# A change to a kernel

A Trainium2 kernel in Tile for eight cores. Each change is traced through the code before it is run; then its result is given, and at the end why.

## The inputs

From the reference program:

~~~python
kernel_name = 'mk_xattn_ffn_d1_seqx_r8_f5a9f1'
~~~

The reference program's inputs, by name, type and shape, before any split over the cores:

~~~text
x: bfloat16 [16, 256, 128]
ctx_1024: bfloat16 [16, 64, 128]
L0_xattn_Wk: bfloat16 [128, 128]
L0_xattn_Wv: bfloat16 [128, 128]
L0_xattn_bv: bfloat16 [128]
L0_xattn_Wq: bfloat16 [128, 128]
L0_xattn_bq: bfloat16 [128]
L0_xattn_Wo: bfloat16 [128, 128]
L0_xattn_bo: bfloat16 [128]
L0_ffn_Wr: bfloat16 [128, 8]
L0_ffn_br: bfloat16 [8]
L0_ffn_W1: bfloat16 [8, 128, 512]
L0_ffn_b1: bfloat16 [8, 512]
L0_ffn_g1: bfloat16 [8, 512]
L0_ffn_be1: bfloat16 [8, 512]
L0_ffn_W2: bfloat16 [8, 512, 128]
L0_ffn_b2: bfloat16 [8, 128]
L0_ffn_g2: bfloat16 [8, 128]
L0_ffn_be2: bfloat16 [8, 128]
~~~

## The kernel

This version passes the check below.

~~~python
import ml_dtypes
import numpy as np
from concourse import mybir
from concourse.libnrt import (
    PhysicalAddress,
    get_dma_mask_from_physical,
    logical_to_physical_core_id,
)
BF = mybir.dt.bfloat16
F16 = mybir.dt.float16
F32 = mybir.dt.float32
U32 = mybir.dt.uint32
AF = mybir.ActivationFunctionType
ALU = mybir.AluOpType
AX = mybir.AxisListType
ET = mybir.EngineType
EPS = 1e-5
CHIP = ("core_a", "core_b", "hbm")
def input_shard_spec():
    return {"x": (CHIP, None, None), "ctx_1024": (CHIP, None, None)}
def _route(arm, src_rank, dst_rank):
    base = arm.logical - arm.logical % 8
    s = logical_to_physical_core_id(base + src_rank, arm.node_id_4, trn_type="TRN2")
    d = logical_to_physical_core_id(base + dst_rank, arm.node_id_4, trn_type="TRN2")
    return PhysicalAddress.from_phys(d, node_id=arm.node_id_4), get_dma_mask_from_physical(s, d)
def kernel(tc, ins, outs):
    nc = tc.nc
    pe, act, dve, pool, sp = nc.tensor, nc.scalar, nc.vector, nc.gpsimd, nc.sync
    W = {k: ins["L0_ffn_" + k] for k in ("Wr", "br", "W1", "b1", "g1", "be1", "W2", "b2", "g2", "be2")}
    A = {k: ins["L0_xattn_" + k] for k in ("Wk", "Wv", "bv", "Wq", "bq", "Wo", "bo")}
    blob = np.zeros((128, 128 * 3 + 12), np.float32)
    eye = np.eye(128, dtype=np.float32)
    blob[:, 0:128] = eye
    blob[:, 128:256] = eye
    blob[127, 128:256] = -1.0
    blob[:, 255] = 0.0
    blob[0, 256 + 127] = 1.0
    for j in range(4):
        blob[j, 384 + j] = 1.0
        blob[j, 388 + j] = -1.0
        blob[4 + j, 388 + j] = 1.0
    cdram = nc.inline_tensor(blob.astype(ml_dtypes.bfloat16), name="consts_bf")
    sb_cm = tc.sbuf_pool(name="sb", bufs=1)
    wk_cm = tc.sbuf_pool(name="wk", bufs=2)
    ps_cm = tc.psum_pool(name="ps", bufs=1)
    with sb_cm as sb, wk_cm as wk, ps_cm as ps:
        def T(shape, dt, name):
            return sb.tile(shape, dt, name=name)
        def PS(tag, shape, dt, name):
            return ps.tile(shape, dt, name=name, tag=tag, bufs={"z": 3, "h": 2, "a": 1, "s": 1, "m": 1}[tag])
        C = T([128, 396], BF, "C")
        X = T([128, 2, 2, 128], BF, "X")
        CTX = T([128, 128], BF, "CTX")
        WK, WQ, WV, WO = (T([128, 128], BF, n) for n in ("WK", "WQ", "WV", "WO"))
        W1 = T([128, 8, 512], BF, "W1")
        W2 = T([128, 8, 4, 128], BF, "W2")
        W1p = T([128, 8, 512], BF, "W1p")
        W2p = T([128, 8, 4, 128], BF, "W2p")
        GBR = T([16, 512], BF, "GBR")
        BQ = T([128, 2], BF, "BQ")
        BO = T([1, 128], BF, "BO")
        BR = T([1, 8], BF, "BR")
        WR = T([128, 8], BF, "WR")
        G2R = T([12, 2, 128], BF, "G2R")
        FR = T([12, 2, 128], BF, "FR")
        B2R = T([8, 2, 128], BF, "B2R")
        ones = T([128, 128], BF, "ones")
        dve.memset(ones[:], 1.0)
        junk = T([128, 512], BF, "junk")
        dve.memset(junk[:], 0.0)
        IH = T([128, 128], F16, "IH")
        IB = T([128, 128], BF, "IB")
        sp.dma_start(out=X[:], in_=ins["x"][:, :, :].rearrange("b (p a) d -> p b a d", a=2))
        act.dma_start(out=WQ[:], in_=A["Wq"][:, :])
        sp.dma_start(out=WK[:], in_=A["Wk"][:, :])
        act.dma_start(out=BQ[:, 0:1], in_=A["bq"][:].rearrange("(p o) -> p o", o=1))
        act.dma_start(out=WO[:], in_=A["Wo"][:, :])
        act.preload_act_table_set("natural_log_exp_and_others")
        sp.dma_start(out=CTX[:], in_=ins["ctx_1024"][:, :, :].rearrange("b c d -> (b c) d"))
        sp.dma_start(out=WV[:], in_=A["Wv"][:, :])
        sp.dma_start(out=C[:], in_=cdram[:, :])
        pool.affine_select(out=IB[:], in_=ones[:], pattern=[[-1, 128]], compare_op=ALU.is_equal, fill=0.0, base=0, channel_multiplier=1)
        pool.affine_select(out=IH[:], in_=ones[:], pattern=[[-1, 128]], compare_op=ALU.is_equal, fill=0.0, base=0, channel_multiplier=1)
        pool.dma_start(out=BO[:], in_=A["bo"][:].rearrange("(o p) -> o p", o=1))
        pool.dma_start(out=BQ[:, 1:2], in_=A["bv"][:].rearrange("(p o) -> p o", o=1))
        pool.dma_start(out=GBR[0:8, :], in_=W["g1"][:, :])
        pool.dma_start(out=GBR[8:16, :], in_=W["be1"][:, :])
        pool.dma_start(out=W1p[127:128, :, :], in_=W["b1"][:, :].rearrange("(o e) f -> o e f", o=1))
        for e in range(0, 8, 2):
            sp.dma_start(out=W1[:, e:e + 2, :], in_=W["W1"][e:e + 2, :, :].rearrange("e d f -> d e f"))
            if e == 2:
                sp.dma_start(out=W2[:, 0:2], in_=W["W2"][0:2, :, :].rearrange("e (f c) d -> f e c d", c=4))
        for e in range(2, 8, 2):
            sp.dma_start(out=W2[:, e:e + 2], in_=W["W2"][e:e + 2, :, :].rearrange("e (f c) d -> f e c d", c=4))
        pool.dma_start(out=WR[:], in_=W["Wr"][:, :])
        pool.dma_start(out=BR[:], in_=W["br"][:].rearrange("(o p) -> o p", o=1))
        pool.memset(B2R[:], 0.0)
        pool.memset(G2R[:], 0.0)
        pool.memset(FR[:], 0.0)
        pool.dma_start(out=B2R[4:8], in_=W["b2"][:, :].rearrange("(g j) d -> j g d", g=2))
        pool.dma_start(out=G2R[0:4], in_=W["g2"][:, :].rearrange("(g j) d -> j g d", g=2))
        pool.dma_start(out=FR[4:8], in_=W["g2"][:, :].rearrange("(g j) d -> j g d", g=2))
        pool.dma_start(out=FR[8:12], in_=W["be2"][:, :].rearrange("(g j) d -> j g d", g=2))
        iota = T([128, 8], F32, "iota")
        pool.iota(iota[:], pattern=[[1, 8]], base=0, channel_multiplier=0, allow_small_or_imprecise_dtypes=True)
        eps1 = T([128, 1], F32, "eps1")
        dve.memset(eps1[:], EPS)
        xaT = T([128, 2, 256], F16, "xaT")
        dve.memset(xaT[:], 1.0)
        xnT = T([128, 4, 128], F16, "xnT")
        dve.memset(xnT[:], 1.0)
        VO = T([128, 2, 2, 128], F16, "VO")
        dve.memset(VO[:], 0.0)
        O512 = T([128, 1], BF, "O512")
        dve.memset(O512[:], 1.0 / 512)
        O128 = T([128, 1], BF, "O128")
        dve.memset(O128[:], 1.0 / 128)
        ONEH = T([1, 128], F16, "ONEH")
        dve.memset(ONEH[:], 1.0)
        jp = PS("z", [128, 512], F32, "jp")
        def warm(n, w=512):
            for _ in range(n):
                pe.matmul(jp[:, 0:w], lhsT=junk[:, 0:128], rhs=junk[:, 0:w], start=True, stop=True)
        XA = T([128, 4, 128], F16, "XA")
        XN = T([128, 4, 128], F16, "XN")
        st1 = T([128, 4, 6], F32, "st1")
        mv1 = T([128, 4, 2], F32, "mv1")
        lv1 = T([128, 4], F32, "lv1")
        rs1 = T([128, 4], F32, "rs1")
        P = T([128, 2, 2, 64], F16, "P")
        psm = T([128, 4], F32, "psm")
        nmx = T([128, 4], F32, "nmx")
        rinv = T([128, 4], F32, "rinv")
        PT = T([128, 2, 128], F16, "PT")
        X2 = T([128, 4, 128], F32, "X2")
        st2 = T([128, 4, 6], F32, "st2")
        mv2 = T([128, 4, 2], F32, "mv2")
        lv2s = T([128, 4], F32, "lv2s")
        rs2 = T([128, 4], F32, "rs2")
        def bn(b, src, st):
            for a in range(2):
                dve.bn_stats(st[:, 2 * b + a, :], src(2 * b + a))
        def ag(b, st, mv):
            for i in (2 * b, 2 * b + 1):
                dve.bn_aggr(mv[:, i, :], st[:, i, :])
        def rstd(b, mv, lv, rs):
            r = slice(2 * b, 2 * b + 2)
            act.activation(lv[:, r], mv[:, r, 1], AF.Ln, bias=eps1[:, 0:1])
            act.activation(rs[:, r], lv[:, r], AF.Exp, scale=-0.5)
        def norm(b, out, src, mv, rs):
            for i in (2 * b, 2 * b + 1):
                dve.tensor_scalar(out[:, i, :], src(i), mv[:, i, 0:1], rs[:, i:i + 1], op0=ALU.subtract, op1=ALU.mult)
        def turn(b, src, dst):
            tp = PS("h", [128, 2, 128], F16, "tp")
            for a in range(2):
                pe.transpose(tp[:, a, :], src[:, 2 * b + a, :], IH[:])
            return lambda: act.copy(dst, tp[0:127, :, :])
        xs = lambda i: X[:, i // 2, i % 2, :]
        x2s = lambda i: X2[:, i, :]
        W1P = {}
        def prep_w1(e, tag="z"):
            w1_p = PS(tag, [128, 512], F32, "w1_p")
            pe.matmul(w1_p[:], lhsT=C[:, 128:256], rhs=W1[:, e, :], start=True, stop=True)
            return lambda: act.copy(W1p[0:127, e, :], w1_p[0:127, :])
        GB = T([128, 8, 4, 2], BF, "GB")
        def prep_gb():
            gb_p = PS("m", [128, 4, 16], BF, "gb_p")
            for c in range(4):
                pe.transpose(gb_p[:, c, :], GBR[:, c::4], IB[0:16, 0:16])
            dve.tensor_copy(GB[:].rearrange("p e c s -> p c s e"), gb_p[:].rearrange("p c (s e) -> p c s e", s=2))
        def prep_w2(e):
            pool.tensor_tensor(W2p[:, e], W2[:, e], GB[:, e, :, 0:1].broadcast_to([128, 4, 128]), op=ALU.mult)
        CDB = T([8, 2, 4, 128], BF, "CDB")
        G2B = T([12, 2, 4, 128], BF, "G2B")
        CDP, CDRP = {}, {}
        def rows_a(g):
            CDP[g] = PS("a", [128, 4, 2], F32, "cd_p")
            for j in range(4):
                for c in range(4):
                    pe.matmul(CDP[g][:, j, :], lhsT=W2[:, 4 * g + j, c, :], rhs=GB[:, 4 * g + j, c, :], start=c == 0, stop=c == 3)
        def rows_b(g):
            CDc = T([128, 2, 4], BF, f"CDc{g}")
            dve.tensor_copy(CDc[:].rearrange("p s j -> p j s"), CDP[g][:])
            CDP[g] = CDc
        def rows_c(g):
            CDRP[g] = PS("a", [8, 128], BF, "cdr_p")
            pe.transpose(CDRP[g][:], CDP[g][:].rearrange("p s j -> p (s j)"), IB[:])
        def rows_d(g):
            CDR = T([8, 1, 128], BF, f"CDR{g}")
            dve.tensor_tensor(CDR[:, 0, :], CDRP[g][:], B2R[:, g, :], op=ALU.add)
            dve.tensor_tensor(CDB[:, g], CDR[:].broadcast_to([8, 4, 128]), C[0:8, 388:392].rearrange("p (j o) -> p j o", o=1).broadcast_to([8, 4, 128]), op=ALU.mult)
        def prep_g2(g):
            pool.tensor_tensor(G2B[:, g], G2R[:, g:g + 1, :].broadcast_to([12, 4, 128]), C[0:12, 384:388].rearrange("p (j o) -> p j o", o=1).broadcast_to([12, 4, 128]), op=ALU.mult)
        WRp = T([128, 8], F16, "WRp")
        def prep_wr():
            wr_p = PS("m", [128, 8], F32, "wr_p")
            pe.matmul(wr_p[:], lhsT=C[:, 128:256], rhs=WR[:], start=True, stop=False)
            pe.matmul(wr_p[:], lhsT=C[0:1, 256:384], rhs=BR[0:1, :], start=False, stop=True)
            dve.tensor_copy(WRp[:], wr_p[:])
        LG = T([128, 4, 8], F32, "LG")
        mx8 = T([128, 4, 8], F32, "mx8")
        ix8 = T([128, 4, 8], U32, "ix8")
        ixf = T([128, 4, 2], F32, "ixf")
        dl = T([128, 4], F32, "dl")
        ex = T([128, 4], F32, "ex")
        gk = T([128, 4, 2], F32, "gk")
        exq = T([128, 4], F32, "exq")
        geq = T([128, 4, 2, 8], F32, "geq")
        gate = T([128, 4, 8], F32, "gate")
        CM = [[T([128, 2, 12], BF, f"CM{b}{g}") for g in range(2)] for b in range(2)]
        def router_a(b):
            r = slice(2 * b, 2 * b + 2)
            lg_p = PS("m", [128, 2, 8], F32, "lg_p")
            for a in range(2):
                pe.matmul(lg_p[:, a, :], lhsT=xnT[:, 2 * b + a, :], rhs=WRp[:], start=True, stop=True)
            dve.tensor_copy(LG[:, r, :], lg_p[:])
            for i in (2 * b, 2 * b + 1):
                dve.max(mx8[:, i, :], LG[:, i, :])
            for i in (2 * b, 2 * b + 1):
                dve.max_index(ix8[:, i, :], mx8[:, i, :], LG[:, i, :])
            dve.tensor_tensor(dl[:, r], mx8[:, r, 1], mx8[:, r, 0], op=ALU.subtract)
            act.activation(ex[:, r], dl[:, r], AF.Exp)
            dve.tensor_copy(ixf[:, r, :], ix8[:, r, 0:2])
        def router_b(b):
            r = slice(2 * b, 2 * b + 2)
            dve.tensor_scalar(exq[:, r], ex[:, r], 1.0, None, op0=ALU.add)
            dve.reciprocal(gk[:, r, 0], exq[:, r])
            dve.tensor_tensor(gk[:, r, 1], gk[:, r, 0], ex[:, r], op=ALU.mult)
            for a in range(2):
                i = 2 * b + a
                for k in range(2):
                    dve.tensor_scalar(geq[:, i, k, :], iota[:], ixf[:, i, k:k + 1], gk[:, i, k:k + 1], op0=ALU.is_equal, op1=ALU.mult)
            dve.tensor_tensor(gate[:, r, :], geq[:, r, 0, :], geq[:, r, 1, :], op=ALU.add)
            for g in range(2):
                dve.tensor_copy(CM[b][g][:, :, 8:12], gate[:, r, 4 * g:4 * g + 4])
        OUT = T([128, 2, 2, 128], BF, "OUT")
        RCV = T([128, 7, 2, 256], BF, "RCV")
        H, HQ, Z, ST, ACC, WW, WWQ, VEE, R1, R2, S2, MSB, PR, GC = ({} for _ in range(14))
        def mm1(i, hc):
            b, e = i // 8, i % 8
            xr = xnT[:, 2 * b:2 * b + 2, :].rearrange("p a t -> p (a t)")
            if hc == 0:
                H[i] = wk.tile([128, 4, 256], BF, name="H", bufs=4)
                HQ[i] = wk.tile([128, 4, 256], BF, name="HQ", bufs=4)
            hp = PS("h", [128, 2, 256], F32, "hp")
            for k in range(2):
                pe.matmul(hp[:, k, :], lhsT=W1p[:, e, 2 * hc + k::4], rhs=xr, start=True, stop=True)
            act.activation(H[i][:, 2 * hc:2 * hc + 2, :], hp[:], AF.Relu)
        def sq(i, hc):
            hs = slice(2 * hc, 2 * hc + 2)
            eng = pool if hc == 0 and i >= 6 and i < 15 else dve
            eng.tensor_tensor(HQ[i][:, hs, :], H[i][:, hs, :], H[i][:, hs, :], op=ALU.mult)
        def mm2(i):
            g, j, e = i // 4, i % 4, i % 8
            if j % 2 == 0:
                Z[g, j // 2] = PS("z", [128, 2, 256], F32, "zt")
            z = Z[g, j // 2]
            for c in range(4):
                pe.matmul(z[:, j % 2, :], lhsT=W2p[:, e, c, :], rhs=H[i][:, c, :], start=c == 0 and j % 2 == 0, stop=False)
        def stat(i):
            g, j = i // 4, i % 4
            if j == 0:
                ST[g] = PS("s", [128, 2, 2, 4], F32, "st")
            for s, src in ((0, H[i]), (1, HQ[i])):
                for t in range(2):
                    for c in ((0, 1, 2, 3) if s == 0 else (2, 3, 0, 1)):
                        pe.matmul(ST[g][:, t, s, j:j + 1], lhsT=src[:, c, 128 * t:128 * t + 128], rhs=O512[:, 0:1], start=c == (0, 2)[s], stop=c == (3, 1)[s])
        def s1a(g):
            st = ST[g]
            MSB[g] = wk.tile([128, 2, 8], BF, name="MSb")
            msq = wk.tile([128, 2, 4], F32, name="msq")
            ve = wk.tile([128, 2, 4], F32, name="ve")
            lv = wk.tile([128, 2, 4], F32, name="lv")
            VEE[g] = wk.tile([128, 2, 4], F32, name="vee")
            m = wk.tile([128, 2, 4], F32, name="m")
            dve.tensor_copy(m[:], st[:, :, 0, :])
            dve.tensor_tensor(msq[:], m[:], m[:], op=ALU.mult)
            dve.scalar_tensor_tensor(ve[:], st[:, :, 1, :], EPS, msq[:], op0=ALU.add, op1=ALU.subtract)
            dve.tensor_scalar(ve[:], ve[:], EPS, None, op0=ALU.max)
            act.activation(lv[:], ve[:], AF.Ln)
            act.activation(MSB[g][:, :, 4:8], lv[:], AF.Exp, scale=0.5)
            dve.tensor_copy(MSB[g][:, :, 0:4], m[:])
            dve.tensor_scalar(VEE[g][:], ve[:], EPS, None, op0=ALU.mult)
        def s1b(g):
            r1_p = PS("m", [8, 2, 128], BF, "r1_p")
            for t in range(2):
                pe.transpose(r1_p[:, t, :], MSB[g][:, t, :], IB[:])
            R1[g] = wk.tile([8, 256], BF, name="R1")
            dve.tensor_copy(R1[g][:], r1_p[:].rearrange("p t d -> p (t d)"))
        def s2a(g, k):
            if k == 0:
                WW[g] = wk.tile([128, 4, 256], BF, name="WW")
                WWQ[g] = wk.tile([128, 4, 256], BF, name="WWQ")
            for j in (2 * k, 2 * k + 1):
                pe.matmul(Z[g, k][:, j % 2, :], lhsT=CDB[:, g % 2, j, :], rhs=R1[g][:], start=False, stop=j % 2 == 1)
            ks = slice(2 * k, 2 * k + 2)
            act.activation(WW[g][:, ks, :], Z[g, k][:], AF.Relu)
            dve.tensor_tensor(WWQ[g][:, ks, :], WW[g][:, ks, :], WW[g][:, ks, :], op=ALU.mult)
        def s2b(g):
            S2[g] = PS("m", [128, 2, 2, 4], F32, "s2")
            for j in range(4):
                for s, src in ((0, WW[g]), (1, WWQ[g])):
                    for t in range(2):
                        pe.matmul(S2[g][:, t, s, j:j + 1], lhsT=src[:, j, 128 * t:128 * t + 128], rhs=O128[:, 0:1], start=True, stop=True)
        LV2, MU2 = {}, {}
        def s2c(g):
            s2 = S2[g]
            msq2 = wk.tile([128, 2, 4], F32, name="msq2")
            v2 = wk.tile([128, 2, 4], F32, name="v2")
            LV2[g] = wk.tile([128, 2, 4], F32, name="lv2")
            MU2[g] = wk.tile([128, 2, 4], F32, name="mu2")
            dve.tensor_copy(MU2[g][:], s2[:, :, 0, :])
            dve.tensor_tensor(msq2[:], MU2[g][:], MU2[g][:], op=ALU.mult)
            dve.tensor_tensor(v2[:], s2[:, :, 1, :], msq2[:], op=ALU.subtract)
            dve.scalar_tensor_tensor(v2[:], v2[:], 0.0, VEE[g][:], op0=ALU.max, op1=ALU.add)
            act.activation(LV2[g][:], v2[:], AF.Ln)
            act.activation(LV2[g][:], LV2[g][:], AF.Exp, scale=-0.5)
        def s2d(g):
            b, gg = g // 2, g % 2
            cm = CM[b][gg]
            gsl = gate[:, 2 * b:2 * b + 2, 4 * gg:4 * gg + 4]
            dve.tensor_tensor(cm[:, :, 0:4], LV2[g][:], gsl, op=ALU.mult)
            dve.scalar_tensor_tensor(cm[:, :, 4:8], cm[:, :, 0:4], -1.0, MU2[g][:], op0=ALU.mult, op1=ALU.mult)
        def s2e(g):
            r2_p = PS("m", [12, 2, 128], BF, "r2_p")
            for t in range(2):
                pe.transpose(r2_p[:, t, :], CM[g // 2][g % 2][:, t, :], IB[:])
            R2[g] = wk.tile([12, 256], BF, name="R2")
            dve.tensor_copy(R2[g][:], r2_p[:].rearrange("p t d -> p (t d)"))
        def s3a(g, k, tag="m"):
            if k == 0:
                PR[g] = wk.tile([128, 4, 256], BF, name="PR")
            gc = PS(tag, [128, 2, 256], F32, "gc")
            for kk in range(2):
                pe.matmul(gc[:, kk, :], lhsT=G2B[:, g % 2, 2 * k + kk, :], rhs=R2[g][:], start=True, stop=True)
            ks = slice(2 * k, 2 * k + 2)
            dve.tensor_tensor(PR[g][:, ks, :], gc[:], WW[g][:, ks, :], op=ALU.mult)
        def s3b(g, k):
            gg, b = g % 2, g // 2
            if k == 0:
                if gg == 0:
                    ACC[b] = PS("a", [128, 2, 128], F32, "acc")
                for t in range(2):
                    pe.matmul(ACC[b][:, t, :], lhsT=R2[g][:, 128 * t:128 * t + 128], rhs=FR[:, gg, :], start=gg == 0 and t == 0, stop=False)
            for t in range(2):
                for j in (2 * k, 2 * k + 1):
                    pe.matmul(ACC[b][:, t, :], lhsT=PR[g][:, j, 128 * t:128 * t + 128], rhs=IB[:], start=False, stop=gg == 1 and j == 3 and t == 1)
            if gg == 1 and k == 1:
                dve.tensor_tensor(OUT[:, b], ACC[b][:], X2[:, 2 * b:2 * b + 2, :], op=ALU.add)
        def nmax(b, t_p):
            dve.tensor_reduce(nmx[:, 2 * b:2 * b + 2], t_p[:], axis=AX.X, op=ALU.max, negate=True)
        def expo(b, t_p):
            for a in range(2):
                i = 2 * b + a
                act.activation(P[:, b, a, :], t_p[:, a, :], AF.Exp, bias=nmx[:, i:i + 1], accum_out=psm[:, i:i + 1])
        def scores(b, tag):
            t_p = PS(tag, [128, 2, 64], F32, "t_p")
            for a in range(2):
                pe.matmul(t_p[:, a, :], lhsT=xaT[:, b, 128 * a:128 * a + 128], rhs=MQ[:, 64 * b:64 * b + 64], start=True, stop=True)
            return t_p
        def ptrans(b):
            pt_p = PS("h", [128, 128], F16, "pt_p")
            pe.transpose(pt_p[:], P[:, b].rearrange("p a k -> p (a k)"), IH[:])
            dve.tensor_copy(PT[:, b, :], pt_p[:])
            dve.reciprocal(rinv[:, 2 * b:2 * b + 2], psm[:, 2 * b:2 * b + 2])
        def attend(b):
            o_p = PS("s", [128, 2, 128], F32, "o_p")
            pe.matmul(o_p[:], lhsT=PT[:, b, :], rhs=VO[:, b], start=True, stop=True)
            for a in range(2):
                i = 2 * b + a
                dve.scalar_tensor_tensor(X2[:, i, :], o_p[:, a, :], rinv[:, i:i + 1], X[:, b, a, :], op0=ALU.mult, op1=ALU.add)
        with tc.manual_schedule(engines={ET.PE, ET.Activation, ET.DVE, ET.Pool}):
            warm(6)
            bn(0, xs, st1)
            ag(0, st1, mv1)
            rstd(0, mv1, lv1, rs1)
            WQC = T([128, 128], F16, "WQC")
            dve.tensor_tensor(WQC[:, 0:127], WQ[:, 0:127], WQ[:, 127:128].broadcast_to([128, 127]), op=ALU.subtract)
            dve.tensor_copy(WQC[:, 127:128], BQ[:, 0:1])
            bn(1, xs, st1)
            cT_p = PS("a", [128, 128], BF, "cT_p")
            pe.transpose(cT_p[:], CTX[:], IB[:])
            gt_p = PS("m", [128, 128], F32, "gt_p")
            pe.matmul(gt_p[:], lhsT=WK[:], rhs=WQC[:], start=True, stop=True)
            wo_p = PS("s", [128, 128], BF, "wo_p")
            pe.transpose(wo_p[:], WO[:], IB[:])
            cdup = T([128, 2, 2, 64], BF, "cdup")
            dve.tensor_copy(cdup[:], cT_p[:].rearrange("p (b o k) -> p b o k", b=2, o=1).broadcast_to([128, 2, 2, 64]))
            GT = T([128, 128], F16, "GT")
            act.mul(GT[:], gt_p[:], float(1.0 / np.sqrt(128.0)))
            woT = T([128, 128], BF, "woT")
            act.copy(woT[:], wo_p[:])
            norm(0, XA, xs, mv1, rs1)
            ag(1, st1, mv1)
            rstd(1, mv1, lv1, rs1)
            m_p = PS("m", [128, 128], F32, "m_p")
            pe.matmul(m_p[:], lhsT=GT[:], rhs=cdup[:, :, 0, :], start=True, stop=True)
            MQ = T([128, 128], F16, "MQ")
            dve.tensor_copy(MQ[:], m_p[:])
            x0 = turn(0, XA, xaT[0:127, 0, :].rearrange("p (a t) -> p a t", a=2))
            x0()
            hv_p = PS("m", [128, 128], F32, "hv_p")
            pe.matmul(hv_p[:], lhsT=WV[:], rhs=woT[:], start=True, stop=True)
            HV = T([128, 128], F16, "HV")
            act.copy(HV[:], hv_p[:])
            norm(1, XA, xs, mv1, rs1)
            t0 = scores(0, "s")
            nmax(0, t0)
            vo_p = PS("a", [128, 2, 128], F32, "vo_p")
            for b in range(2):
                pe.matmul(vo_p[:, b, :], lhsT=BQ[:, 1:2].broadcast_to([128, 128]), rhs=woT[:], start=True, stop=False)
                pe.matmul(vo_p[:, b, :], lhsT=ones[0:1, :], rhs=BO[0:1, :], start=False, stop=False)
                pe.matmul(vo_p[:, b, :], lhsT=cdup[:, b].rearrange("p a k -> p (a k)"), rhs=HV[:], start=False, stop=True)
            expo(0, t0)
            for a in range(2):
                act.copy(VO[64 * a:64 * a + 64, :, a, :], vo_p[64 * a:64 * a + 64, :, :])
            x1 = turn(1, XA, xaT[0:127, 1, :].rearrange("p (a t) -> p a t", a=2))
            x1()
            w0 = prep_w1(0)
            t1 = scores(1, "m")
            nmax(1, t1)
            w0()
            expo(1, t1)
            ptrans(0)
            w1 = prep_w1(1)
            attend(0)
            w1()
            bn(0, x2s, st2)
            ptrans(1)
            ag(0, st2, mv2)
            rstd(0, mv2, lv2s, rs2)
            w2 = prep_w1(2)
            attend(1)
            w2()
            norm(0, XN, x2s, mv2, rs2)
            bn(1, x2s, st2)
            ag(1, st2, mv2)
            rstd(1, mv2, lv2s, rs2)
            w3 = prep_w1(3)
            n0 = turn(0, XN, xnT[0:127, 0:2, :])
            n0()
            w3()
            prep_gb()
            prep_w2(0)
            prep_w2(1)
            norm(1, XN, x2s, mv2, rs2)
            for i in range(16):
                q, r = i // 4, i % 4
                if q >= 1 and r == 1:
                    s1a(q - 1)
                mm1(i, 0)
                sq(i, 0)
                mm1(i, 1)
                if i == 0:
                    n1 = turn(1, XN, xnT[0:127, 2:4, :])
                    n1()
                    prep_wr()
                if i < 4:
                    prep_w1(4 + i, "a")()
                if 2 <= i < 8:
                    prep_w2(i)
                if i in (6, 7):
                    prep_g2(i - 6)
                if i in (4, 6):
                    rows_c(i // 2 - 2)
                    rows_d(i // 2 - 2)
                if i in (1, 3):
                    router_a(i // 2)
                if i in (2, 4):
                    router_b(i // 2 - 1)
                if q >= 1 and r == 2:
                    s2a(q - 1, 0)
                if q >= 1 and r == 3:
                    s2a(q - 1, 1)
                if q >= 2 and r == 0:
                    s2b(q - 2)
                    s2c(q - 2)
                if q >= 2 and r == 1:
                    s3a(q - 2, 0)
                if q >= 2 and r == 2:
                    s3b(q - 2, 1)
                sq(i, 1)
                if q >= 2 and r == 0:
                    s2d(q - 2)
                if i >= 1:
                    mm2(i - 1)
                if q >= 2 and r == 1:
                    s3b(q - 2, 0)
                    s3a(q - 2, 1)
                if i >= 1:
                    stat(i - 1)
                if i in (3, 5):
                    rows_a(i // 2 - 1)
                    rows_b(i // 2 - 1)
                if q >= 1 and r == 1:
                    s1b(q - 1)
                if q >= 2 and r == 0:
                    s2e(q - 2)
            mm2(15)
            s2b(2)
            s2c(2)
            stat(15)
            s2d(2)
            s1a(3)
            s2e(2)
            s1b(3)
            s3a(2, 0)
            s2a(3, 0)
            s3b(2, 0)
            s2a(3, 1)
            s3a(2, 1)
            s2b(3)
            s2c(3)
            s3b(2, 1)
            s2d(3)
            s2e(3)
            s3a(3, 0)
            s3a(3, 1, "h")
            s3b(3, 0)
            s3b(3, 1)
        o = outs[0][:, :, :].rearrange("(r b) (p a) d -> p r b (a d)", b=2, a=2)
        n_in = None
        with tc.collective(replica_groups=[list(range(8))], shared_outs=[RCV[:]], sems=1) as cc:
            (recv,) = cc.sems
            for arm in tc.SwitchCoreId([ET.Pool, ET.SP], n=256):
                rank = arm.logical % 8
                if rank:
                    pa, mask = _route(arm, rank, 0)
                    cc.remote_dma(RCV[:, rank - 1], OUT[:].rearrange("p b a d -> p b (a d)"), remote_sem=recv, pid=pa.pnc, routing_id=pa.rid, dma_engine_mask=mask)
                else:
                    total = sum(_route(arm, r, 0)[1].bit_count() for r in range(1, 8))
                    cc.wait_entry_barrier(synchronizes=[RCV[:]])
                    cc.wait_inc(recv, total, acquire=[RCV[:]])
                    sp.dma_start(out=o[:, 0], in_=OUT[:].rearrange("p b a d -> p b (a d)"))
                    sp.dma_start(out=o[:, 1:8], in_=RCV[:])
~~~

## The check

Each version is built for the chip and then run in the instruction-level simulator with its race detector on. The run must end, and the outputs must be finite and agree with the reference within bounds. A version can fail by a data race, a semaphore race, a deadlock, NaN or inf, wrong values, a read of memory that it has not written, or a refusal by the build. The simulator fills memory that was never written with NaN and refuses most reads of bytes that still belong to an earlier tile. Tile gives a tile its slot at its first write; tiles of one tag take their slots in the order in which the code first writes them, while other ready work may be reordered; a deadlock over slots is found when the kernel is built. The race detector takes semaphore waits and drains, with what follows from them, as order. Queue order serves between TensorE's matmuls and transposes, except in the row-tile case below; on another engine it does not order a compute instruction's write after an earlier compute instruction's read, whatever the distance. It also counts as data races, when nothing orders them, two engines on one PSUM bank and 32-partition quadrant, reads included; two matmuls from different row tiles of one tiling mode into one bank and quadrant; and two Pool instructions in which different Q7 cores both read or both write the same 16 partitions, the cores being counted from each operand's start partition. A wait on an engine's compute instruction covers its earlier compute instructions. Most reads of SBUF or PSUM bytes last written under another tensor's name are refused, padding included.

## Change 1, to the kernel above

~~~diff
--- before.py
+++ after.py
@@ -49,6 +49,7 @@
         def PS(tag, shape, dt, name):
             return ps.tile(shape, dt, name=name, tag=tag, bufs={"z": 3, "h": 2, "a": 1, "s": 1, "m": 1}[tag])
         C = T([128, 396], BF, "C")
+        IB = C[:, 0:128]
         X = T([128, 2, 2, 128], BF, "X")
         CTX = T([128, 128], BF, "CTX")
         WK, WQ, WV, WO = (T([128, 128], BF, n) for n in ("WK", "WQ", "WV", "WO"))
@@ -69,18 +70,15 @@
         junk = T([128, 512], BF, "junk")
         dve.memset(junk[:], 0.0)
         IH = T([128, 128], F16, "IH")
-        IB = T([128, 128], BF, "IB")
         sp.dma_start(out=X[:], in_=ins["x"][:, :, :].rearrange("b (p a) d -> p b a d", a=2))
         act.dma_start(out=WQ[:], in_=A["Wq"][:, :])
-        sp.dma_start(out=WK[:], in_=A["Wk"][:, :])
-        act.dma_start(out=BQ[:, 0:1], in_=A["bq"][:].rearrange("(p o) -> p o", o=1))
-        act.dma_start(out=WO[:], in_=A["Wo"][:, :])
+        sp.dma_start(out=C[:], in_=cdram[:, :])
+        act.dma_start(out=WK[:], in_=A["Wk"][:, :])
         act.preload_act_table_set("natural_log_exp_and_others")
+        sp.dma_start(out=BQ[:, 0:1], in_=A["bq"][:].rearrange("(p o) -> p o", o=1))
         sp.dma_start(out=CTX[:], in_=ins["ctx_1024"][:, :, :].rearrange("b c d -> (b c) d"))
+        sp.dma_start(out=WO[:], in_=A["Wo"][:, :])
         sp.dma_start(out=WV[:], in_=A["Wv"][:, :])
-        sp.dma_start(out=C[:], in_=cdram[:, :])
-        pool.affine_select(out=IB[:], in_=ones[:], pattern=[[-1, 128]], compare_op=ALU.is_equal, fill=0.0, base=0, channel_multiplier=1)
-        pool.affine_select(out=IH[:], in_=ones[:], pattern=[[-1, 128]], compare_op=ALU.is_equal, fill=0.0, base=0, channel_multiplier=1)
         pool.dma_start(out=BO[:], in_=A["bo"][:].rearrange("(o p) -> o p", o=1))
         pool.dma_start(out=BQ[:, 1:2], in_=A["bv"][:].rearrange("(p o) -> p o", o=1))
         pool.dma_start(out=GBR[0:8, :], in_=W["g1"][:, :])
@@ -184,11 +182,11 @@
             CDP[g] = CDc
         def rows_c(g):
             CDRP[g] = PS("a", [8, 128], BF, "cdr_p")
-            pe.transpose(CDRP[g][:], CDP[g][:].rearrange("p s j -> p (s j)"), IB[:])
+            pe.transpose(CDRP[g][:], CDP[g][:].rearrange("p s j -> p (s j)"), IB)
         def rows_d(g):
             CDR = T([8, 1, 128], BF, f"CDR{g}")
             dve.tensor_tensor(CDR[:, 0, :], CDRP[g][:], B2R[:, g, :], op=ALU.add)
-            dve.tensor_tensor(CDB[:, g], CDR[:].broadcast_to([8, 4, 128]), C[0:8, 388:392].rearrange("p (j o) -> p j o", o=1).broadcast_to([8, 4, 128]), op=ALU.mult)
+            pool.tensor_tensor(CDB[:, g], CDR[:].broadcast_to([8, 4, 128]), C[0:8, 388:392].rearrange("p (j o) -> p j o", o=1).broadcast_to([8, 4, 128]), op=ALU.mult)
         def prep_g2(g):
             pool.tensor_tensor(G2B[:, g], G2R[:, g:g + 1, :].broadcast_to([12, 4, 128]), C[0:12, 384:388].rearrange("p (j o) -> p j o", o=1).broadcast_to([12, 4, 128]), op=ALU.mult)
         WRp = T([128, 8], F16, "WRp")
@@ -207,32 +205,36 @@
         exq = T([128, 4], F32, "exq")
         geq = T([128, 4, 2, 8], F32, "geq")
         gate = T([128, 4, 8], F32, "gate")
-        CM = [[T([128, 2, 12], BF, f"CM{b}{g}") for g in range(2)] for b in range(2)]
-        def router_a(b):
-            r = slice(2 * b, 2 * b + 2)
-            lg_p = PS("m", [128, 2, 8], F32, "lg_p")
-            for a in range(2):
-                pe.matmul(lg_p[:, a, :], lhsT=xnT[:, 2 * b + a, :], rhs=WRp[:], start=True, stop=True)
-            dve.tensor_copy(LG[:, r, :], lg_p[:])
-            for i in (2 * b, 2 * b + 1):
-                dve.max(mx8[:, i, :], LG[:, i, :])
-            for i in (2 * b, 2 * b + 1):
-                dve.max_index(ix8[:, i, :], mx8[:, i, :], LG[:, i, :])
-            dve.tensor_tensor(dl[:, r], mx8[:, r, 1], mx8[:, r, 0], op=ALU.subtract)
-            act.activation(ex[:, r], dl[:, r], AF.Exp)
-            dve.tensor_copy(ixf[:, r, :], ix8[:, r, 0:2])
-        def router_b(b):
-            r = slice(2 * b, 2 * b + 2)
-            dve.tensor_scalar(exq[:, r], ex[:, r], 1.0, None, op0=ALU.add)
-            dve.reciprocal(gk[:, r, 0], exq[:, r])
-            dve.tensor_tensor(gk[:, r, 1], gk[:, r, 0], ex[:, r], op=ALU.mult)
-            for a in range(2):
-                i = 2 * b + a
-                for k in range(2):
-                    dve.tensor_scalar(geq[:, i, k, :], iota[:], ixf[:, i, k:k + 1], gk[:, i, k:k + 1], op0=ALU.is_equal, op1=ALU.mult)
-            dve.tensor_tensor(gate[:, r, :], geq[:, r, 0, :], geq[:, r, 1, :], op=ALU.add)
-            for g in range(2):
-                dve.tensor_copy(CM[b][g][:, :, 8:12], gate[:, r, 4 * g:4 * g + 4])
+        CM = T([128, 2, 2, 2, 12], BF, "CM")
+        gte = T([128, 4, 2, 8], F32, "gte")
+        def router(part):
+            if part == 0:
+                lg_p = PS("m", [128, 4, 8], F32, "lg_p")
+                for i in range(4):
+                    pe.matmul(lg_p[:, i, :], lhsT=xnT[:, i, :], rhs=WRp[:], start=True, stop=True)
+                dve.tensor_copy(LG[:], lg_p[:])
+            elif part == 1:
+                for i in range(4):
+                    dve.max(mx8[:, i, :], LG[:, i, :])
+                for i in range(4):
+                    dve.max_index(ix8[:, i, :], mx8[:, i, :], LG[:, i, :])
+                dve.tensor_tensor(dl[:], mx8[:, :, 1], mx8[:, :, 0], op=ALU.subtract)
+                dve.tensor_copy(ixf[:], ix8[:, :, 0:2])
+                act.activation(ex[:], dl[:], AF.Exp)
+            elif part == 2:
+                dve.tensor_tensor(geq[:], iota[:].rearrange("p (a k e) -> p a k e", a=1, k=1).broadcast_to([128, 4, 2, 8]), ixf[:].rearrange("p a (k e) -> p a k e", e=1).broadcast_to([128, 4, 2, 8]), op=ALU.is_equal)
+                dve.tensor_scalar(exq[:], ex[:], 1.0, None, op0=ALU.add)
+            elif part == 3:
+                dve.reciprocal(gk[:, :, 0], exq[:])
+            elif part == 4:
+                dve.tensor_tensor(gk[:, :, 1], gk[:, :, 0], ex[:], op=ALU.mult)
+            elif part == 5:
+                dve.tensor_tensor(gte[:], geq[:], gk[:].rearrange("p a (k e) -> p a k e", e=1).broadcast_to([128, 4, 2, 8]), op=ALU.mult)
+            elif part == 6:
+                dve.tensor_tensor(gate[:], gte[:, :, 0, :], gte[:, :, 1, :], op=ALU.add)
+            else:
+                for g in range(2):
+                    dve.tensor_copy(CM[:, :, g, :, 8:12], gate[:, :, 4 * g:4 * g + 4].rearrange("p (b a) e -> p b a e", b=2))
         OUT = T([128, 2, 2, 128], BF, "OUT")
         RCV = T([128, 7, 2, 256], BF, "RCV")
         H, HQ, Z, ST, ACC, WW, WWQ, VEE, R1, R2, S2, MSB, PR, GC = ({} for _ in range(14))
@@ -284,7 +286,7 @@
         def s1b(g):
             r1_p = PS("m", [8, 2, 128], BF, "r1_p")
             for t in range(2):
-                pe.transpose(r1_p[:, t, :], MSB[g][:, t, :], IB[:])
+                pe.transpose(r1_p[:, t, :], MSB[g][:, t, :], IB)
             R1[g] = wk.tile([8, 256], BF, name="R1")
             dve.tensor_copy(R1[g][:], r1_p[:].rearrange("p t d -> p (t d)"))
         def s2a(g, k):
@@ -317,14 +319,14 @@
             act.activation(LV2[g][:], LV2[g][:], AF.Exp, scale=-0.5)
         def s2d(g):
             b, gg = g // 2, g % 2
-            cm = CM[b][gg]
+            cm = CM[:, b, gg]
             gsl = gate[:, 2 * b:2 * b + 2, 4 * gg:4 * gg + 4]
             dve.tensor_tensor(cm[:, :, 0:4], LV2[g][:], gsl, op=ALU.mult)
             dve.scalar_tensor_tensor(cm[:, :, 4:8], cm[:, :, 0:4], -1.0, MU2[g][:], op0=ALU.mult, op1=ALU.mult)
         def s2e(g):
             r2_p = PS("m", [12, 2, 128], BF, "r2_p")
             for t in range(2):
-                pe.transpose(r2_p[:, t, :], CM[g // 2][g % 2][:, t, :], IB[:])
+                pe.transpose(r2_p[:, t, :], CM[:, g // 2, g % 2, t, :], IB)
             R2[g] = wk.tile([12, 256], BF, name="R2")
             dve.tensor_copy(R2[g][:], r2_p[:].rearrange("p t d -> p (t d)"))
         def s3a(g, k, tag="m"):
@@ -344,7 +346,7 @@
                     pe.matmul(ACC[b][:, t, :], lhsT=R2[g][:, 128 * t:128 * t + 128], rhs=FR[:, gg, :], start=gg == 0 and t == 0, stop=False)
             for t in range(2):
                 for j in (2 * k, 2 * k + 1):
-                    pe.matmul(ACC[b][:, t, :], lhsT=PR[g][:, j, 128 * t:128 * t + 128], rhs=IB[:], start=False, stop=gg == 1 and j == 3 and t == 1)
+                    pe.matmul(ACC[b][:, t, :], lhsT=PR[g][:, j, 128 * t:128 * t + 128], rhs=IB, start=False, stop=gg == 1 and j == 3 and t == 1)
             if gg == 1 and k == 1:
                 dve.tensor_tensor(OUT[:, b], ACC[b][:], X2[:, 2 * b:2 * b + 2, :], op=ALU.add)
         def nmax(b, t_p):
@@ -377,35 +379,36 @@
             WQC = T([128, 128], F16, "WQC")
             dve.tensor_tensor(WQC[:, 0:127], WQ[:, 0:127], WQ[:, 127:128].broadcast_to([128, 127]), op=ALU.subtract)
             dve.tensor_copy(WQC[:, 127:128], BQ[:, 0:1])
-            bn(1, xs, st1)
-            cT_p = PS("a", [128, 128], BF, "cT_p")
-            pe.transpose(cT_p[:], CTX[:], IB[:])
+            dve.tensor_copy(IH[:], IB)
+            dve.bn_stats(st1[:, 2, :], X[:, 1, 0, :])
+            norm(0, XA, xs, mv1, rs1)
             gt_p = PS("m", [128, 128], F32, "gt_p")
             pe.matmul(gt_p[:], lhsT=WK[:], rhs=WQC[:], start=True, stop=True)
+            cT_p = PS("a", [128, 128], BF, "cT_p")
+            pe.transpose(cT_p[:], CTX[:], IB)
             wo_p = PS("s", [128, 128], BF, "wo_p")
-            pe.transpose(wo_p[:], WO[:], IB[:])
-            cdup = T([128, 2, 2, 64], BF, "cdup")
-            dve.tensor_copy(cdup[:], cT_p[:].rearrange("p (b o k) -> p b o k", b=2, o=1).broadcast_to([128, 2, 2, 64]))
+            pe.transpose(wo_p[:], WO[:], IB)
             GT = T([128, 128], F16, "GT")
             act.mul(GT[:], gt_p[:], float(1.0 / np.sqrt(128.0)))
+            cdup = T([128, 2, 2, 64], BF, "cdup")
+            act.copy(cdup[:], cT_p[:].rearrange("p (b o k) -> p b o k", b=2, o=1).broadcast_to([128, 2, 2, 64]))
             woT = T([128, 128], BF, "woT")
             act.copy(woT[:], wo_p[:])
-            norm(0, XA, xs, mv1, rs1)
-            ag(1, st1, mv1)
-            rstd(1, mv1, lv1, rs1)
             m_p = PS("m", [128, 128], F32, "m_p")
             pe.matmul(m_p[:], lhsT=GT[:], rhs=cdup[:, :, 0, :], start=True, stop=True)
+            x0 = turn(0, XA, xaT[0:127, 0, :].rearrange("p (a t) -> p a t", a=2))
+            dve.bn_stats(st1[:, 3, :], X[:, 1, 1, :])
             MQ = T([128, 128], F16, "MQ")
             dve.tensor_copy(MQ[:], m_p[:])
-            x0 = turn(0, XA, xaT[0:127, 0, :].rearrange("p (a t) -> p a t", a=2))
+            ag(1, st1, mv1)
             x0()
+            rstd(1, mv1, lv1, rs1)
+            t0 = scores(0, "s")
+            nmax(0, t0)
             hv_p = PS("m", [128, 128], F32, "hv_p")
             pe.matmul(hv_p[:], lhsT=WV[:], rhs=woT[:], start=True, stop=True)
             HV = T([128, 128], F16, "HV")
             act.copy(HV[:], hv_p[:])
-            norm(1, XA, xs, mv1, rs1)
-            t0 = scores(0, "s")
-            nmax(0, t0)
             vo_p = PS("a", [128, 2, 128], F32, "vo_p")
             for b in range(2):
                 pe.matmul(vo_p[:, b, :], lhsT=BQ[:, 1:2].broadcast_to([128, 128]), rhs=woT[:], start=True, stop=False)
@@ -414,104 +417,101 @@
             expo(0, t0)
             for a in range(2):
                 act.copy(VO[64 * a:64 * a + 64, :, a, :], vo_p[64 * a:64 * a + 64, :, :])
+            norm(1, XA, xs, mv1, rs1)
+            ptrans(0)
             x1 = turn(1, XA, xaT[0:127, 1, :].rearrange("p (a t) -> p a t", a=2))
+            w0 = prep_w1(0)
+            w0()
+            attend(0)
             x1()
-            w0 = prep_w1(0)
+            w1 = prep_w1(1)
+            w1()
+            bn(0, x2s, st2)
+            ag(0, st2, mv2)
+            rstd(0, mv2, lv2s, rs2)
             t1 = scores(1, "m")
             nmax(1, t1)
-            w0()
             expo(1, t1)
-            ptrans(0)
-            w1 = prep_w1(1)
-            attend(0)
-            w1()
-            bn(0, x2s, st2)
-            ptrans(1)
-            ag(0, st2, mv2)
-            rstd(0, mv2, lv2s, rs2)
-            w2 = prep_w1(2)
-            attend(1)
-            w2()
+            warm(3)
             norm(0, XN, x2s, mv2, rs2)
-            bn(1, x2s, st2)
-            ag(1, st2, mv2)
-            rstd(1, mv2, lv2s, rs2)
-            w3 = prep_w1(3)
             n0 = turn(0, XN, xnT[0:127, 0:2, :])
             n0()
-            w3()
+            w2 = prep_w1(2)
+            w2()
             prep_gb()
             prep_w2(0)
             prep_w2(1)
-            norm(1, XN, x2s, mv2, rs2)
-            for i in range(16):
+            warm(2)
+            for i in range(17):
                 q, r = i // 4, i % 4
                 if q >= 1 and r == 1:
                     s1a(q - 1)
-                mm1(i, 0)
-                sq(i, 0)
-                mm1(i, 1)
+                if i < 16:
+                    mm1(i, 0)
+                    sq(i, 0)
                 if i == 0:
+                    ptrans(1)
+                if i < 16:
+                    mm1(i, 1)
+                if i == 0:
+                    attend(1)
+                    bn(1, x2s, st2)
+                    ag(1, st2, mv2)
+                    rstd(1, mv2, lv2s, rs2)
+                if i == 1:
+                    norm(1, XN, x2s, mv2, rs2)
                     n1 = turn(1, XN, xnT[0:127, 2:4, :])
                     n1()
                     prep_wr()
-                if i < 4:
-                    prep_w1(4 + i, "a")()
+                if i < 5:
+                    prep_w1(3 + i, "a")()
                 if 2 <= i < 8:
                     prep_w2(i)
                 if i in (6, 7):
                     prep_g2(i - 6)
+                if i == 2:
+                    router(0)
+                for part in {3: (1,), 4: (2, 3), 5: (4, 5), 6: (6, 7)}.get(i, ()):
+                    router(part)
                 if i in (4, 6):
                     rows_c(i // 2 - 2)
                     rows_d(i // 2 - 2)
-                if i in (1, 3):
-                    router_a(i // 2)
-                if i in (2, 4):
-                    router_b(i // 2 - 1)
                 if q >= 1 and r == 2:
                     s2a(q - 1, 0)
                 if q >= 1 and r == 3:
+                    s2b(q - 1)
+                    s2c(q - 1)
+                if i < 16:
+                    sq(i, 1)
+                if q >= 1 and r == 2:
                     s2a(q - 1, 1)
                 if q >= 2 and r == 0:
-                    s2b(q - 2)
-                    s2c(q - 2)
-                if q >= 2 and r == 1:
-                    s3a(q - 2, 0)
-                if q >= 2 and r == 2:
-                    s3b(q - 2, 1)
-                sq(i, 1)
-                if q >= 2 and r == 0:
-                    s2d(q - 2)
+                    s2e(q - 2)
                 if i >= 1:
                     mm2(i - 1)
-                if q >= 2 and r == 1:
-                    s3b(q - 2, 0)
-                    s3a(q - 2, 1)
+                if q >= 2 and r == 0:
+                    s3a(q - 2, 0)
                 if i >= 1:
                     stat(i - 1)
+                if q >= 2 and r == 0:
+                    s3a(q - 2, 1)
+                    s3b(q - 2, 0)
+                if q >= 2 and r == 1:
+                    s3b(q - 2, 1)
                 if i in (3, 5):
                     rows_a(i // 2 - 1)
                     rows_b(i // 2 - 1)
                 if q >= 1 and r == 1:
                     s1b(q - 1)
-                if q >= 2 and r == 0:
-                    s2e(q - 2)
-            mm2(15)
-            s2b(2)
-            s2c(2)
-            stat(15)
-            s2d(2)
+                if q >= 1 and r == 3:
+                    s2d(q - 1)
             s1a(3)
-            s2e(2)
+            s3b(2, 1)
             s1b(3)
-            s3a(2, 0)
             s2a(3, 0)
-            s3b(2, 0)
             s2a(3, 1)
-            s3a(2, 1)
             s2b(3)
             s2c(3)
-            s3b(2, 1)
             s2d(3)
             s2e(3)
             s3a(3, 0)
~~~

### Trace

1. Hunks in order.
 - `IB` becomes the view `C[:, 0:128]`. The `IB` tile and both `affine_select`s go.
 - Input DMAs move between the SP and ACT queues.
 - `rows_c` takes the view, and `rows_d`'s product moves from `dve` to `pool` (CDB, CDR, C).
 - `router_a/b` become `router(part)` with one CM tile `[128,2,2,2,12]` and a new `gte`.
 - `s1b`, `s2d`, `s2e` and `s3b` use the view and slices of CM.
 - In the prologue, IH is copied by DVE, bn(1) is split, and `cdup` is copied by ACT. `scores(0)`, `ptrans` and `attend` are reordered, and `warm(3)` and `warm(2)` are added (tag z).
 - The loop runs 17 trips. ptrans(1), attend(1), `prep_w1(3+i,"a")`, the router parts and s2*/s3* move.
 - The tail is shortened.

2. Constants. `blob[:, 0:128] = eye`, and later blob edits touch only columns 128 and above, so the view is the identity. C is filled by `sp.dma_start(out=C[:], ...)` ahead of every reader. IH is written by `dve.tensor_copy(IH[:], IB)` before `turn(0)`, its first reader. `IB[0:16, 0:16]` in `prep_gb` slices an access pattern, which stays valid. Nothing still reads a removed tile.

3. DMAs. BQ column 0 now comes through SP and column 1 still through Pool, so the bytes are disjoint. WK, WO, WQ, WV, CTX and X are each written once before use. No DMA casts or accumulates, so SP and ACT are legal issuers.

4. CDB on Pool. CDR `[8,1,128]`, C and CDB are all SBUF. The Trainium skill's PSUM page bars GpSimd from PSUM, and `CDRP` is still read by `dve`. All operands start at partition 0, so core 0 serves them all. The reader, `s2a(0,0)`, comes at i=6, after `rows_d(0)` at i=4; for g=1 it is i=10 against i=6. Tile supplies the cross-engine wait.

5. Router shapes. `iota` is `[128,1,1,8]` broadcast to `[128,4,2,8]`; `ixf` is `[128,4,2,1]` broadcast to the same. That is three free dimensions, all starting at partition 0. Does this exceed the instruction? The skill speaks of three 3-D patterns for tensor_tensor, and partitions are carried separately by the channel count, so three free dimensions fit. Values: `geq` is 0/1, `gte = geq*gk`, and the sum over k gives the same gate as before.

6. Router timing. Part 0 is at i=2 and reads all four xnT slices; the second half comes from `n1()` at i=1, and WRp from prep_wr at i=1. Part 1 is at i=3, parts 2,3 at i=4, 4,5 at i=5, 6,7 at i=6. `s2d(0)` at i=7 reads gate after part 6; `s2e(0)` at i=8 reads CM columns 8:12 from part 7 and 0:8 from `s2d(0)`. All twelve columns are written.

7. Prologue values. `bn_stats(st1[:, 2, :])` and `st1[:, 3, :]` both precede `ag(1, ...)`, then `rstd(1)`, then `norm(1)`. `norm(0)` follows `rstd(0)`. `scores(0)` follows MQ and x0(). `attend(0)` follows PT, rinv and the VO copies. `scores(1)` and `expo(1)` precede ptrans(1) at i=0. bn(1) on X2 follows attend(1), and `norm(1, XN)` at i=1 precedes n1. Before i=8 the mm1 uses only b=0, from n0().

8. Tags m, s, a, one slot each.
 - m: gt_p (read by GT), m_p (MQ), hv_p (HV), t1 (nmax, expo), gb_p, wr_p, lg_p. Each reader is written before the next first write. From then on r1_p at i=5, s2 at i=7, r2_p, gc and gc at i=8 each have a DVE reader at once.
 - s: wo_p (woT), t0 (nmax, expo(0)), o_p, o_p at i=0, ST[0] at i=1. `s1a(0)` at i=5 precedes `stat(4)`.
 - a: cT_p (cdup), vo_p (VO), w1_p for e=3..7 at i=0..4. At i=3 CDP[0] is written and read by `rows_b`, then at i=4 e=7 is written and copied, then CDRP[0]; CDP[1] is at i=5, CDRP[1] at i=6. ACC[0] spans i=8 to `s3b(1,1)` at i=13, and ACC[1] starts at i=16. Nothing overlaps.

9. Tag z, three slots. jp is now held until `warm(2)`. First writes: jp, w1_p(0), w1_p(1), w1_p(2). Does the fourth wait for jp, whose last write comes later on PE? `w0()` and `w1()` precede `prep_w1(2)`, so two slots are free, and Tile allocates from a free pool rather than by a fixed turn. Then Z[0,0] at i=1, Z[0,1] at i=3, Z[1,0] at i=5; both of group 0 are released at i=6, before Z[1,1] at i=7. Z[2,0] at i=9 takes the other, Z[2,1] at i=11 follows `s2a(1,*)` at i=10, and Z[3,1] at i=15 follows i=14. Two slots suffice until jp is gone.

10. Tag h, two slots: tp (x0), pt_p, tp (x1), tp (n0), then at i=0 hp, pt_p, hp, with every reader before a third live tile. No slot wait points forward, so the written order is a serial schedule without a cycle.

11. Loop work. W1p e=3 is prepared at i=0 and used at i=3; e=7 at i=4, used at i=7. W2p e=2 is made at i=2 and used by `mm2(2)` at i=3. Trip 16 has q=4, r=0: mm1 and sq are guarded by `i < 16`; it runs s2e(2), mm2(15), s3a(2,0), stat(15), s3a(2,1), s3b(2,0). s2d(2) ran at i=15. The tail's `s1a(3)` then has all of ST[3], and `s3b(2,1)` and group 3 run once each.

12. wk rotation, two buffers. WW[2] at i=14 replaces WW[0], last read at i=8; PR[2] at i=16 replaces PR[0], last read at i=9; VEE and LV2 are consumed within their trips. H has four buffers and is read one trip later. Accumulation: ACC still starts only at `gg == 0 and t == 0`, before its other matmuls, so the bank's bits are cleared once.

13. Weighing. No ordering gap, unwritten byte or illegal operand turned up. The riskiest new hold is jp across `prep_w1(2)`, closed by `w0()` and `w1()` having freed z slots. The next is the CM merge, closed by part 7 at i=6 ahead of s2e(0). The forecast is a pass, with residual risk in slot choice and the wider broadcasts.

Verdict before the run: it passes the check (chance of passing: 86 in 100).

### Result

The version passed the check.

## Why change 1 passed

A near version read memory that it had not written, or went out of bounds:

~~~text
concourse.bass_interp.WorkerFailure: Worker process crashed during simulation: 1 (exit code 1), 2 (exit code 1), 3 (exit code 1), 4 (exit code 1), 5 (exit code 1), 6 (exit code 1), 7 (exit code 1), 8 (exit code 1)
Worker 1 raised RuntimeError: Attempt to read data for sbuf tensor gate_204 (id: 65) accessed memory that's uninitialized
(The other workers' errors are in this exception's `raised`, and on stderr.)
~~~

From that version to this one:

~~~diff
--- before.py
+++ after.py
@@ -472,6 +472,6 @@
                 if i == 2:
                     router(0)
-                if 3 <= i < 10:
-                    router(i - 2)
+                for part in {3: (1,), 4: (2, 3), 5: (4, 5), 6: (6, 7)}.get(i, ()):
+                    router(part)
                 if i in (4, 6):
                     rows_c(i // 2 - 2)
~~~

The place most easily broken is the split router, because `s2d(0)` now comes one trip earlier than before, at i=7 instead of i=8, while the gate values it reads are written later, at i=6 instead of i=2. It runs under `if q >= 1 and r == 3`, so first at i=7, and reads `gsl = gate[:, 2 * b:2 * b + 2, 4 * gg:4 * gg + 4]`. Gate is written only by `router(6)`. The passing line `for part in {3: (1,), 4: (2, 3), 5: (4, 5), 6: (6, 7)}.get(i, ())` puts parts 6 and 7 at i=6, one trip ahead of that read and two ahead of `s2e(0)` at i=8.

The near version has `router(i - 2)` under `if 3 <= i < 10`: part 5 at i=7, part 6 at i=8, part 7 at i=9. There `s2d(0)` at i=7 reads gate before anything writes it. The message says a read of `gate_204` "accessed memory that's uninitialized"; it does not name the reader, which must be `s2d(0)`, since every other read of gate is coded after part 6. `s2e(0)` at i=8 would also transpose CM columns 8:12 before part 7 at i=9 (not run).

The rule is the check's: a version can fail by a read of memory that it has not written, as here in `s2d(0)`. Tile orders accesses by the code's order, so a write coded after a read cannot feed it.

On a chip. No chip run of this version is shown, and a pass in the simulator leaves that open.

The trace in hindsight. The forecast was right. Step 6 decided it: it sets part 6 at i=6 against `s2d(0)` at i=7, and part 7 against `s2e(0)` at i=8. Step 12 says "VEE and LV2 are consumed within their trips"; that holds for LV2 alone. VEE[0] is written by `s1a(0)` at i=5 and read by `s2c(0)` at i=7; with two buffers, VEE[2] first comes at i=13, so the verdict stands. The pass settles the open doubts about z slots in step 9 and about the broadcasts in step 5 for the build and simulator. Step 13 ranks the jp hold first, though the near version broke at gate.

To carry over. When a computation is cut into parts spread over loop trips while its consumer is moved earlier, tabulate the trip of each part against the consumer's first trip, for every tile the parts write.
